# A change to a kernel

A Trainium2 kernel in raw Bass. Each change is traced through the code before it is run; then its result is given, and at the end why.

## The inputs

From the reference program:

~~~python
kernel_name = 'mk_adj_ffn_d2_adj_256_98c791'
~~~

The reference program's inputs, by name, type and shape:

~~~text
x: float32 [64, 256, 256]
adj: float32 [64, 256, 256]
nodemask: float32 [64, 256]
L0_gnn_W: float32 [256, 256]
L0_gnn_b: float32 [256]
L0_ffn_sW1: float32 [256, 256]
L0_ffn_sb1: float32 [256]
L0_ffn_sW2: float32 [256, 128]
L0_ffn_sb2: float32 [128]
L0_ffn_sW3: float32 [128, 256]
L0_ffn_sb3: float32 [256]
L0_ffn_eW1: float32 [4, 256, 128]
L0_ffn_eb1: float32 [4, 128]
L0_ffn_eW2: float32 [4, 128, 64]
L0_ffn_eb2: float32 [4, 64]
L0_ffn_eW3: float32 [4, 64, 256]
L0_ffn_eb3: float32 [4, 256]
L0_ffn_gW: float32 [256, 4]
L0_ffn_gb: float32 [4]
L1_gnn_W: float32 [256, 256]
L1_gnn_b: float32 [256]
L1_ffn_router_w: float32 [8, 256]
L1_ffn_w1: float32 [8, 256, 256]
L1_ffn_b1: float32 [8, 256]
L1_ffn_w2: float32 [8, 256, 256]
L1_ffn_b2: float32 [8, 256]
~~~

## The kernel

This version passes the check below. Parts that the changes do not touch are left out, as marked.

~~~python
from contextlib import ExitStack
import numpy as np
import concourse.bass as bass
from concourse import mybir
fp32 = mybir.dt.float32
f32r = mybir.dt.float32r
bf16 = mybir.dt.bfloat16
i32 = mybir.dt.int32
ALU = mybir.AluOpType
ACT = mybir.ActivationFunctionType
AX = mybir.AxisListType
P = 128
GRAPHS, N, D = 64, 256, 256
TOK = GRAPHS * N
T = 4
PT = T * P
PAIRS = GRAPHS // 2
RING = 4
KD = D // P
E0, E1 = 4, 8
EH1, EH2 = 128, 64
# ... lines 22 to 24 left out
CAP = TOK + P
# ... lines 26 to 30 left out
C_ID, C_TRI, C_SEL, C_MH, C_ML = 0, 128, 256, 512, 513
C_REV8, C_REV4, C_CAP, C_TOK, C_J, C_PAD = 514, 522, 526, 526 + R, 530 + R, 530 + R + NJ
C_POW = C_PAD + ROW
C_ALL = C_POW + PACK
# ... lines 35 to 62 left out
BANK, USE, HI_USE, USES, HI_USES = {}, {}, {}, [0] * 8, [0] * 8
for _j, _b in JOBS:
    USES[_b] += 1
    BANK[_j], USE[_j] = _b, USES[_b]
    if _j in SPLIT:
        HI_USES[_b] += 1
        HI_USE[_j] = HI_USES[_b]
W0 = {}
_at = 0
for _n, _c in [("g0", KD * D), ("g1", KD * D), ("sW1", KD * D), ("eW1", E0 * KD * EH1), ("sW2", KD * P), ("eW2", E0 * P),
               ("sW3", D), ("eW3", 2 * D), ("gW", KD * E0)]:
# ... lines 74 to 81 stand in the diff
    bias_parts = nc.dram_tensor("bias_parts", (2, 2 * E1, D), fp32, kind="Internal").ap()
    ctx = ExitStack()
    with ctx:
        def sem(name):
            return ctx.enter_context(nc.semaphore(name))
        def keep(name, shape, dt=fp32, stack=ctx):
            return stack.enter_context(nc.sbuf_tensor(name, shape, dt))
        cst = keep("cst", [P, C_ALL])
        ones_r = keep("ones_r", [P, PT], f32r)
        id_r = keep("id_r", [P, P], f32r)
        sel_r = keep("sel_r", [P, 2 * P], f32r)
        tri_b = keep("tri_b", [P, P], bf16)
# ... lines 94 to 104 stand in the diff
        minus_half = keep("minus_half", [P, 16])
# ... lines 106 to 112 left out
        idx = [keep(f"idx_{s}", [P, 2, T], i32) for s in range(2)]
# ... lines 114 to 120 stand in the diff
        otmp = keep("otmp", [16, D], fp32, stage_stack)
        mb_stage = keep("mb_stage", [2 * E1, D], fp32, stage_stack)
        mb_hi = keep("mb_hi", [2 * E1, D], f32r, stage_stack)
        mb_lo = keep("mb_lo", [2 * E1, D], f32r, stage_stack)
        stage_stack.close()
        A = ExitStack()
        def ka(name, shape, dt=fp32):
            return keep(name, shape, dt, A)
        xnY = ka("xnY", [P, T, D])
        xThY, xTlY = ka("xThY", [P, KD, PT], f32r), ka("xTlY", [P, KD, PT], f32r)
        ThY, TlY = ka("ThY", [P, T, D], f32r), ka("TlY", [P, T, D], f32r)
        xnB = ka("xnB", [P, T, D])
        xThB, xTlB = ka("xThB", [P, KD, PT], f32r), ka("xTlB", [P, KD, PT], f32r)
# ... lines 134 to 140 left out
        xThA, xTlA = ka("xThA", [P, KD, PT], f32r), ka("xTlA", [P, KD, PT], f32r)
# ... lines 142 to 154 left out
        ch = {n: ka("ch_" + n, [P, 2 * T, E1]) for n in ("lg", "key", "ex", "pr", "r1", "oh1", "r2", "oh2", "msk", "w", "c")}
# ... lines 156 to 165 left out
        def kc(name, shape, dt=fp32):
            return keep(name, shape, dt, C)
        WC = 2 * KD * D
# ... lines 169 to 186 left out
        ps = [ctx.enter_context(nc.psum_tensor(f"bank{b}", [P, 512], fp32)) for b in range(8)]
        bank_full = [sem(f"bank_full{b}") for b in range(8)]
        hi_done = [sem(f"hi_done{b}") for b in range(8)]
# ... lines 190 to 196 stand in the diff
        var_ready = {q: sem("var_ready" + q) for q in "0123"}
        rstd_ready = {q: sem("rstd_ready" + q) for q in "0123"}
        xn_ready = {q: sem("xn_ready" + q) for q in "0123"}
        nb_steps = sem("power_steps")
        scale_ready = sem("scale_ready")
        x1_ready, x3_ready = sem("x1_ready"), sem("x3_ready")
        shift_ready, exp_ready, diff_ready, exp2_ready, cb_ready = (sem(s) for s in ("shift_ready", "exp_ready", "diff_ready", "exp2_ready", "cb_ready"))
        gated, gh_ready = sem("gated"), sem("gh_ready")
        mask_ready, idx_ready = sem("mask_ready"), sem("idx_ready")
        choice_steps, dz_ready = sem("choice_steps"), sem("dz_ready")
        pow_ready = {q: sem("pow_ready" + q) for q in "0123"}
        st_ready, mv_ready = {q: sem("st_ready" + q) for q in "0123"}, {q: sem("mv_ready" + q) for q in "0123"}
        scattered = [sem(f"scattered{s}") for s in range(2)]
        last_scattered = [sem(f"last_scattered{r}") for r in range(2)]
        counts_ready, padded, table_ready = sem("counts_ready"), sem("padded"), sem("table_ready")
# ... lines 212 to 220 left out
        dve_setup, act_steps, a_done, b_steps, mb_steps = (sem(n) for n in ("dve_setup", "act_steps", "a_done", "b_steps", "mb_steps"))
        b1_clear = sem("b1_clear")
        mask_turned, mask_loaded, held = sem("mask_turned"), sem("mask_loaded"), sem("held")
        block = ctx.enter_context(nc.Block())
        def val(n, per, k):
            turn, a_turn, first = n
            return first * per + k if a_turn == 0 else turn * (a_turn * per) + (first * per + k)
# ... lines 228 to 232 left out
            return bass.ds(val(n, per, 0), count)
# ... lines 234 to 239 stand in the diff
            eng.sem_inc(held, 1)
# ... lines 241 to 289 left out
        def _(sp):
            sp.dma_start(cst[:, :], a["consts"]).then_inc(misc, 16)
            sp.dma_start(mask_rows[:, :], a["nodemask"]).then_inc(mask_loaded, 16)
# ... lines 293 to 310 stand in the diff
                rows = rows_of(n, PT, PT)
                sp.dma_start(x[slot(n)][:, :, :], a["x"][rows, :].rearrange("(t p) f -> p t f", p=P)).then_inc(x_loaded[slot(n)], 16)
            def load_adj(n):
# ... lines 314 to 327 stand in the diff
                for h in range(4):
                    experts = mstage[:, h * quarter * WC:(h + 1) * quarter * WC].rearrange("p (e w k n) -> p e w k n", e=quarter, w=2, k=KD)
                    for w, name in enumerate(("w1", "w2")):
                        for e in range(quarter):
                            sp.dma_start(experts[:, e, w, :, :], kp(a[name][h * quarter + e])).then_inc(mw_loaded[h], 16)
            def step(k):
# ... lines 334 to 343 left out
                if starts(k):
                    if active(d):
# ... lines 346 to 351 stand in the diff
                for row in loaded(mybir.EngineType.SP, cnt_i, r * E1, E1, E1 * CAP):
                    sp.dma_start(routed[r][bass.ds(row, P), :], fillers).then_inc(padded, 16)
# ... lines 354 to 358 left out
            sp.wait_ge(mb_kept, 2 * 16)
            sp.wait_ge(b1_clear, 1)
            for i, row in enumerate((0, 1)):
                sp.dma_start(b1r[row:row + 1, :].bitcast(fp32), bias_parts[i].rearrange("(a e) n -> a (e n)", a=1)).then_inc(m_loaded, 16)
            sp.wait_ge(padded, (R + E1) * 16)
# ... lines 364 to 378 left out
        def _(act):
            def freed(job, n, ins):
                ins.then_inc(bank_free[BANK[job]], 1)
            def full(job, n):
                act.wait_ge(bank_full[BANK[job]], val(n, USES[BANK[job]], USE[job]))
# ... lines 384 to 389 stand in the diff
                    t = 2 * gph + i
                    ins = nc.scalar.activation(dst[:, t, :], ps[BANK[job]][:, i * D:(i + 1) * D], ACT.Copy, scale=d[:, t:t + 1])
                ins.then_inc(hi_done[BANK[job]], 1)
            def expert_out(i, n):
                job = f"EP{i}"
                full(job, n)
                nc.scalar.activation(ef[:, i, :], ps[BANK[job]][:, :], ACT.Relu, bias=eb2[:, i:i + 1]).then_inc(bank_free[BANK[job]], 1)
            def conv_out(job, n, dst, gph, d):
# ... lines 398 to 401 left out
                ins.then_inc(bank_free[BANK[job]], 1)
            def norm(n, q, src, dst):
                act.wait_ge(rstd_ready[q], val(n, 1, 1))
                for t in range(T):
                    ins = nc.scalar.activation(dst[:, t, 0:D], src[:, t, :], ACT.Identity, scale=rs[q][:, t:t + 1], bias=rs[q][:, 12 + t:13 + t])
                ins.then_inc(xn_ready[q], 1)
            def degrees(n):
                act.wait_ge(adj_loaded[slot(n, 2)], adj_value(n))
# ... lines 410 to 418 stand in the diff
            def router_in(n, i):
                job = f"xT3k{i}"
                full(job, n)
                nc.scalar.activation(xT3[:, i, :], ps[BANK[job]][:, :], ACT.Copy).then_inc(bank_free[BANK[job]], 1)
            def weights_high(h):
                quarter = E1 // 4
                act.wait_ge(mw_loaded[h], 16 * 2 * quarter)
                cols = slice(h * quarter * WC, (h + 1) * quarter * WC)
                nc.scalar.activation(w1h[:, cols], mstage[:, cols], ACT.Copy).then_inc(mw_hi, 1)
            def step(k):
                a, b, c, d, nxt = k, ago(k, 1), ago(k, 2), ago(k, 3), ago(k, -1)
                A, B, C_, D_ = active(a), active(b), active(c), active(d)
                last = k[1] == 0 and k[2] == STEPS - 1
# ... lines 432 to 437 stand in the diff
                    act.wait_ge(scale_ready, val(a, 1, 1))
# ... lines 439 to 445 stand in the diff
                    high_scaled("T0g1", a, ThA, 1, dsc[slot(a)][:, 0, :])
# ... lines 447 to 458 left out
                if B or D_:
                    act.wait_ge(shift_ready, val(b, 1, 1))
                    nc.scalar.activation(ch["ex"][:, :, :], ch["key"][:, :, :], ACT.Exp).then_inc(exp_ready, 1)
                if last:
                    weights_high(2)
# ... lines 464 to 472 stand in the diff
                    high("S2", b, s2h[:, :], ACT.Relu)
                if B or D_:
                    act.wait_ge(diff_ready, val(b, 1, 1))
                    nc.scalar.activation(ch["pr"][:, 0:T, :], ch["w"][:, 0:T, :], ACT.Exp).then_inc(exp2_ready, 1)
# ... lines 477 to 488 left out
                if B:
                    full("CBT", b)
                    nc.scalar.activation(cbT[0:16, :], ps[BANK["CBT"]][0:16, :], ACT.Copy).then_inc(bank_free[BANK["CBT"]], 1)
# ... lines 492 to 494 left out
                if B:
                    expert_out(1, b)
                    for i in range(2):
                        act.wait_ge(gated, val(b, 2, i + 1))
                        nc.scalar.activation(gh[:, i, :], ps[BANK[f"G{i}"]][:, :], ACT.Copy).then_inc(gh_ready, 1)
# ... lines 500 to 505 stand in the diff
                if C_:
                    act.wait_ge(scattered[slot(c, 2)], scatter_value(c))
                    norm(c, "3", x[slot(c)], pay[slot(c, 2)])
            rows = bass.ds(0, PT)
# ... lines 510 to 535 stand in the diff
                act.wait_ge(rows_full, n + 1)
                nc.scalar.activation(gTh[v][:, :], ps[v][:, :], ACT.Copy).then_inc(gT_hi, 1)
            def gelu(t, u, later):
                n, v = unit_of(t, u, later), (u + later) % V2
                act.wait_ge(hid_full, n + 1)
                nc.scalar.activation(hf[v][:, :], ps[2 + v][:, :], ACT.Gelu).then_inc(hf_ready, 1)
            def hidden_high(t, u, later):
                n, v = unit_of(t, u, later), (u + later) % V2
                act.wait_ge(hidT_full, n + 1)
                nc.scalar.activation(hTh[v][:, :], ps[4 + v][:, :], ACT.Copy).then_inc(hT_hi, 1)
            def weighted(t, u, r):
                n, v, q = unit_of(t, u), u % V2, u % U
                act.wait_ge(out_full, n + 1)
                for i in range(UT):
                    half = ps[6 + v][:, i * D:(i + 1) * D]
# ... lines 551 to 571 left out
        def _(dve):
            V = nc.vector
            def low(job, n, dst, hi, op=None):
                dve.wait_ge(hi_done[BANK[job]], val(n, HI_USES[BANK[job]], HI_USE[job]))
                bank = ps[BANK[job]]
                if op is None:
                    ins = V.tensor_tensor(dst, bank[:, :], hi, ALU.subtract)
# ... lines 579 to 584 stand in the diff
                    t = 2 * gph + i
                    ins = V.scalar_tensor_tensor(out=dst[:, t, :], in0=ps[BANK[job]][:, i * D:(i + 1) * D], scalar=d[:, t:t + 1],
                                                 in1=hi[:, t, :].bitcast(fp32), op0=ALU.mult, op1=ALU.subtract)
                ins.then_inc(bank_free[BANK[job]], 1)
# ... lines 589 to 614 left out
            def choices(b, d, B, D_):
                k = [0]
                def after(ins):
                    k[0] += 1
                    ins.then_inc(choice_steps, 1)
# ... lines 620 to 622 left out
                b8 = lambda ap: ap.unsqueeze(2).to_broadcast([P, 2 * T, E1])
                F = slice(None)
                if B:
# ... lines 626 to 632 stand in the diff
                else:
                    V.sem_inc(choice_steps, 1)
                    k[0] += 1
                if D_:
                    job = "RL"
                    dve.wait_ge(bank_full[BANK[job]], val(d, USES[BANK[job]], USE[job]))
                    V.tensor_copy(ch["lg"][:, T:2 * T, :], ps[BANK[job]][:, 0:T * E1].rearrange("p (t e) -> p t e", t=T))\
                        .then_inc(bank_free[BANK[job]], 1)
                    dve.wait_ge(bank_free[BANK[job]], val(d, USES[BANK[job]], USE[job] + 1))
# ... lines 642 to 707 left out
                if D_:
# ... lines 709 to 726 left out
                    V.tensor_tensor(base[:, :], ps[BANK[job]][:, T * R:(T + 1) * R], base[:, :], ALU.add).then_inc(bank_free[BANK[job]], 1)
# ... lines 728 to 735 left out
                else:
# ... lines 737 to 745 stand in the diff
                    low(f"ATg{q}", n, flat(ATl, q), flat(ATh, q).bitcast(fp32))
            def weights_low(h):
                quarter = E1 * WC // 4
                dve.wait_ge(mw_hi, h + 1)
                cols = slice(h * quarter, (h + 1) * quarter)
                V.tensor_tensor(w1l[:, cols], mstage[:, cols], w1h[:, cols].bitcast(fp32), ALU.subtract).then_inc(mw_ready, 1)
            def step(k):
# ... lines 753 to 762 left out
                if A:
# ... lines 764 to 770 stand in the diff
                    low_scaled("T0g1", a, TlA, ThA, 1, dsc[slot(a)][:, 0, :])
                if B:
                    for m in range(2):
                        low(f"S1m{m}", b, hl[:, m, :], hh[:, m, :].bitcast(fp32), ALU.max)
                go()
                go()
# ... lines 777 to 783 stand in the diff
                        low(f"E1e{i}", b, hl[:, 2 + i, :], hh[:, 2 + i, :].bitcast(fp32), ALU.max)
# ... lines 785 to 796 left out
                for i in range(2):
                    if B:
                        low(f"E1e{2 + i}", b, hl[:, i, :], hh[:, i, :].bitcast(fp32), ALU.max)
                    go()
# ... lines 801 to 806 stand in the diff
                if starts(k):
                    scales(nxt)
                if B:
                    for i in range(2):
                        job = f"G{i}"
                        dve.wait_ge(bank_full[BANK[job]], val(b, USES[BANK[job]], USE[job]))
                        dve.wait_ge(bank_free[BANK[f"EP{i}"]], val(b, USES[BANK[f"EP{i}"]], USE[f"EP{i}"] + 1))
                        V.tensor_tensor(ps[BANK[job]][:, :], ps[BANK[job]][:, :], ef[:, i, :], ALU.mult).then_inc(gated, 1)
                    for i in range(2):
                        job = f"G{i}"
                        dve.wait_ge(gh_ready, val(b, 2, i + 1))
                        V.tensor_tensor(gl[:, i, :], ps[BANK[job]][:, :], gh[:, i, :].bitcast(fp32), ALU.subtract).then_inc(bank_free[BANK[job]], 1)
# ... lines 819 to 825 left out
                if B:
                    for q in range(2):
                        job = f"O1g{q}"
                        dve.wait_ge(bank_full[BANK[job]], val(b, USES[BANK[job]], USE[job]))
                        half = x[slot(b)][:, 2 * q:2 * q + 2, :].rearrange("p a b -> p (a b)")
                        V.tensor_tensor(half, half, ps[BANK[job]][:, :], ALU.add).then_inc(bank_free[BANK[job]], 1)
                    for q in range(2):
                        dve.wait_ge(bank_free[BANK[f"O1g{q}"]], val(b, USES[BANK[f"O1g{q}"]], USE[f"O1g{q}"] + 1))
            c0, n = W0["eW2"]
            V.memset(stage[:, c0:c0 + n], 0.0).then_inc(w_ready, 1)
            V.memset(bstage[:, :], 0.0)
            V.memset(ostage[:, :], 0.0).then_inc(w_ready, 1)
            V.memset(minus_half[:, :], -0.5)
            V.memset(ch["lg"][:, :, :], KEY_FLOOR)
            V.memset(ch["pr"][:, :, :], 0.0)
            V.memset(cbT[:, :].bitcast(fp32), 0.0)
# ... lines 842 to 847 stand in the diff
            V.memset(ones_r[:, :].bitcast(fp32), 1.0).then_inc(dve_setup, 1)
            dve.wait_ge(dve_setup, 2)
            dve.wait_ge(misc, 16)
# ... lines 851 to 856 left out
            V.tensor_copy(mask_cols[:, :], ps[0][:, 0:P]).then_inc(dve_setup, 1)
            dve.wait_ge(dve_setup, 3)
            for b in range(8):
                V.sem_inc(bank_free[b], 1)
            first = (None, 0, 0)
            dve.wait_ge(x_loaded[0], 16)
# ... lines 863 to 891 stand in the diff
            def b_step(ins):
# ... lines 893 to 937 left out
            def finish(t, u, r):
# ... lines 939 to 943 left out
                if r == 0:
                    for i in range(UT):
                        ins = V.scalar_tensor_tensor(out=ysb[q][:, i, :], in0=g[q][:, i, 0:D], scalar=g[q][:, i, D + 3:D + 4],
# ... lines 947 to 966 left out
        def _(pool):
# ... lines 968 to 979 left out
            def residual(n, name, add, ready):
                for q in range(2):
                    job = f"{name}g{q}"
                    pool.wait_ge(bank_free[BANK[job]], val(n, USES[BANK[job]], USE[job] + 1))
                    half = lambda b: b[:, 2 * q:2 * q + 2, :].rearrange("p a b -> p (a b)")
# ... lines 985 to 1037 left out
        def _(pe):
            mm, turn = nc.tensor.matmul, nc.tensor.transpose
# ... lines 1040 to 1046 left out
            def mm3(o, left, right, start, stop):
                mm(o, left[0], right[0], start=start, stop=False)
                mm(o, left[0], right[1], start=False, stop=False)
                return mm(o, left[1], right[0], start=False, stop=stop)
            def W(name, lo, cols):
                return w0(0, name, lo, cols), w0(1, name, lo, cols)
            def transposes(n, name, src, blocks=range(KD)):
                for k in blocks:
                    job = f"{name}k{k}"
                    free(job, n)
# ... lines 1057 to 1063 stand in the diff
                    job = f"{name}g{q}"
                    free(job, n)
# ... lines 1066 to 1075 stand in the diff
                    job = f"{name}g{q}"
                    free(job, n)
                    for i in range(2):
                        o = ps[BANK[job]][:, i * D:(i + 1) * D]
                        for jb in range(2):
                            cols = slice(i * P, (i + 1) * P)
# ... lines 1082 to 1087 left out
            def dense(n, job, weights, rights, bias):
                free(job, n)
                o = ps[BANK[job]][:, :]
                if bias is not None:
                    mm(o, brow[:, bias:bias + P], ones_r[:, :], start=True, stop=False)
                for k, (w, x_) in enumerate(zip(weights, rights)):
                    ins = mm3(o, w, x_, bias is None and k == 0, k == len(weights) - 1)
# ... lines 1095 to 1101 stand in the diff
                dense(n, f"EP{i}", [W("eW2", (2 * i + e) * P, P) for e in range(2)], [H[(2 * (i + 1) + e) % 4] for e in range(2)], None)
            H = [(hh[:, m, :], hl[:, m, :]) for m in range(4)]
# ... lines 1104 to 1106 left out
            def lead_adj(n):
                pe.wait_ge(adj_loaded[slot(n, 2)], adj_value(n))
                for q in range(2):
                    job = f"ATg{q}"
                    free(job, n)
                    for jb in range(2):
# ... lines 1113 to 1126 stand in the diff
                if D_:
# ... lines 1128 to 1134 stand in the diff
                    for i in range(KD):
                        read_out(f"xT1k{i}", b)
                    job = "GL"
                    free(job, b)
                    for t in range(T):
                        o = ps[BANK[job]][:, t * 2 * E0:(t + 1) * 2 * E0]
                        for i in range(KD):
                            cols = slice(t * P, (t + 1) * P)
                            mm(o, xThB[:, i, cols], gWp[:, i, :], start=(i == 0), stop=False)
                            ins = mm(o[:, 0:E0], xTlB[:, i, cols], gWp[:, i, 0:E0], start=False, stop=(i == KD - 1))
# ... lines 1145 to 1151 stand in the diff
                    for t in range(T):
                        for i in range(KD):
                            ins = mm(ps[BANK[job]][:, t * E1:(t + 1) * E1], xT3[:, i, t * P:(t + 1) * P], rW[:, i, :], start=(i == 0), stop=(i == KD - 1))
# ... lines 1155 to 1157 left out
                if C_:
                    pe.wait_ge(xn_ready["2"], val(c, 1, 1))
                    transposes(c, "xT2", xnY)
# ... lines 1161 to 1169 stand in the diff
                    experts_in(b, 3)
# ... lines 1171 to 1203 left out
                if B:
                    for i in range(2):
                        if i == 1 and starts(k):
                            lead_adj(nxt)
                        parts = [(q, ps[BANK[f"O1g{q}"]][:, i * D:(i + 1) * D], slice((2 * q + i) * P, (2 * q + i + 1) * P)) for q in range(2)]
# ... lines 1209 to 1213 left out
                        for e in range(2):
                            if i == 0:
                                read_out(f"G{e}", b)
                            for q, o, cols in parts:
                                ins = mm3(o, (gh[:, e, cols], gl[:, e, cols]), W("eW3", e * D, D), False, e == 1)
                                if e == 1 and i == 1:
                                    filled(f"O1g{q}", ins)
# ... lines 1221 to 1227 stand in the diff
                for i in range(UT):
# ... lines 1229 to 1231 left out
                ins.then_inc(full, 1)
# ... lines 1233 to 1238 left out
            def product(bank, w, h, l, experts, full, between=None):
                kept = None
                for i, e in enumerate(experts):
# ... lines 1242 to 1245 left out
                    for k in range(KD):
                        cols = slice((i * KD + k) * P, (i * KD + k + 1) * P)
# ... lines 1248 to 1314 left out
~~~

## The check

Each version is built for the chip and then run in the instruction-level simulator with its race detector on. The run must end, and the outputs must be finite and agree with the reference within bounds. A version can fail by a data race, a semaphore race, a deadlock, NaN or inf, wrong values, a read of memory that it has not written, or a refusal by the build. The simulator fills memory that was never written with NaN and refuses most reads of bytes that still belong to an earlier tile. The race detector takes semaphore waits and drains, with what follows from them, as order. Queue order serves between TensorE's matmuls and transposes, except in the row-tile case below; on another engine it does not order a compute instruction's write after an earlier compute instruction's read, whatever the distance. It also counts as data races, when nothing orders them, two engines on one PSUM bank and 32-partition quadrant, reads included; two matmuls from different row tiles of one tiling mode into one bank and quadrant; and two Pool instructions in which different Q7 cores both read or both write the same 16 partitions, the cores being counted from each operand's start partition. A wait on an engine's compute instruction covers its earlier compute instructions. Most reads of SBUF or PSUM bytes last written under another tensor's name are refused, padding included.

## Change 1, to the kernel above

~~~diff
--- before.py
+++ after.py
@@ -74,8 +74,10 @@
     W0[_n] = (_at, _c)
     _at += _c
 W0_COLS = _at
-B0 = {"g0": 0, "g1": D, "sb1": 2 * D, "eb1": 3 * D, "sb2": 3 * D + E0 * EH1}
-B0_COLS = 3 * D + E0 * EH1 + P
+B0 = {"g0": 0, "g1": D, "sb1": 2 * D, "gb": 3 * D, "eb1": 3 * D + E0, "sb2": 3 * D + E0 + E0 * EH1}
+FOLDED = B0["sb2"]
+B0_COLS = FOLDED + P
+LIFT = 1.0
 LOW_ROW = 32
 def build(nc, a, out):
     routed = [nc.dram_tensor(f"routed{r}", (E1 * CAP + E1 * P, ROW), fp32, kind="Internal").ap() for r in range(2)]
@@ -94,11 +96,10 @@
         ones_b = keep("ones_b", [P, P], bf16)
         w0h = keep("w0h", [P, W0_COLS], f32r)
         w0l = keep("w0l", [P, W0_COLS], f32r)
-        brow = keep("brow", [P, B0_COLS], f32r)
+        brow = keep("brow", [P, P], f32r)
         o_bias = keep("o_bias", [P, D], f32r)
         eb2 = keep("eb2", [P, 2])
         rW = keep("rW", [P, KD, E1])
-        gb = keep("gb", [P, E0])
         gWp = keep("gWp", [P, KD, 2 * E0], f32r)
         base = keep("base", [P, R])
         tok = keep("tok", [P, T])
@@ -114,7 +115,8 @@
         stage_stack = ExitStack()
         stage = keep("stage", [P, W0_COLS], fp32, stage_stack)
         bstage = keep("bstage", [P, B0_COLS], fp32, stage_stack)
-        btmp = keep("btmp", [P, B0_COLS], f32r, stage_stack)
+        btmp = keep("btmp", [P, P], f32r, stage_stack)
+        minus_ones = keep("minus_ones", [P, P], fp32, stage_stack)
         ostage = keep("ostage", [16, D], fp32, stage_stack)
         ohi = keep("ohi", [16, D], f32r, stage_stack)
         olo = keep("olo", [16, D], f32r, stage_stack)
@@ -190,7 +192,9 @@
         bank_free = [sem(f"bank_free{b}") for b in range(8)]
         w_loaded, w_hi, w_ready = sem("w_loaded"), sem("w_hi"), sem("w_ready")
         mb_kept = sem("mb_kept")
-        bias_loaded, o_copied = sem("bias_loaded"), sem("o_copied")
+        bias_loaded, rows_in = sem("bias_loaded"), sem("bias_rows_in")
+        fold_in = [sem(f"fold_in{i}") for i in range(3)]
+        fold_sum, folded = sem("fold_sum"), sem("folded")
         misc = sem("setup_steps")
         x_loaded, adj_loaded = [sem(f"x_loaded{s}") for s in range(RING)], [sem(f"adj_loaded{s}") for s in range(2)]
         deg_ready = sem("deg_ready")
@@ -234,6 +238,24 @@
         def w0(half, name, lo, cols):
             c0, _ = W0[name]
             return (w0h, w0l)[half][:, c0 + lo:c0 + lo + cols]
+        W0_SPLIT = (0, KD * D, W0["sW2"][0] - E0 * KD * EH1, W0["sW2"][0], W0_COLS)
+        part = lambda name: stage[:, W0[name][0]:W0[name][0] + W0[name][1]]
+        by_k = lambda name: part(name).rearrange("p (k n) -> p k n", k=KD)
+        by_expert = part("eW1").rearrange("p (e k n) -> p e k n", e=E0, k=KD)
+        bias_row = lambda name, n: bstage[:, B0[name]:B0[name] + n]
+        def fold_places(i):
+            return ([("g0", ps[4][:, 0:D])], [("g1", ps[5][:, 0:D]), ("sW1", ps[5][:, D:2 * D]), ("gW", ps[7][:, 0:E0])], [("eW1", ps[6][:, :])])[i]
+        BIAS_OF = {"g0": ("g0", D), "g1": ("g1", D), "sW1": ("sb1", D), "gW": ("gb", E0), "eW1": ("eb1", E0 * EH1)}
+        def fold_products(i):
+            for name, o in fold_places(i):
+                yield o, bias_row(*BIAS_OF[name]), [by_expert[:, :, k, :] if name == "eW1" else by_k(name)[:, k, :] for k in range(KD)]
+        def fold_views(i):
+            for name, o in fold_places(i):
+                if name == "eW1":
+                    for k in range(KD):
+                        yield by_expert[:, :, k, :], o.rearrange("p (e n) -> p e n", e=E0)
+                else:
+                    yield by_k(name), o.unsqueeze(1).to_broadcast([P, KD, BIAS_OF[name][1]])
         def b3(ap, n):
             return ap.unsqueeze(2).to_broadcast([P, T, n])
         def hold(eng):
@@ -293,18 +315,18 @@
             col = lambda name: stage[:, W0[name][0]:W0[name][0] + W0[name][1]]
             kp = lambda ap: ap.rearrange("(k p) n -> p k n", p=P)
             k2 = lambda ap, k: ap.rearrange("p (k n) -> p k n", k=k)
-            sp.dma_start(k2(col("g0"), KD), kp(a["g0W"])).then_inc(w_loaded, 16)
-            sp.dma_start(k2(col("g1"), KD), kp(a["g1W"])).then_inc(w_loaded, 16)
-            sp.dma_start(k2(col("sW1"), KD), kp(a["sW1"])).then_inc(w_loaded, 16)
+            sp.dma_start(k2(col("g0"), KD), kp(a["g0W"])).then_inc(fold_in[0], 16)
+            sp.dma_start(k2(col("g1"), KD), kp(a["g1W"])).then_inc(fold_in[1], 16)
+            sp.dma_start(k2(col("sW1"), KD), kp(a["sW1"])).then_inc(fold_in[1], 16)
+            sp.dma_start(k2(col("gW"), KD), kp(a["gW"])).then_inc(fold_in[1], 16)
+            for e in range(E0):
+                sp.dma_start(k2(col("eW1")[:, e * D:(e + 1) * D], KD), kp(a["eW1"][e])).then_inc(fold_in[2], 16)
             sp.dma_start(k2(col("sW2"), KD), kp(a["sW2"])).then_inc(w_loaded, 16)
             sp.dma_start(col("sW3"), a["sW3"]).then_inc(w_loaded, 16)
             sp.dma_start(k2(col("eW3"), 2), a["eW3"].rearrange("(b e) g o -> (e g) b o", b=2)).then_inc(w_loaded, 16)
-            sp.dma_start(k2(col("gW"), KD), kp(a["gW"])).then_inc(w_loaded, 16)
+            sp.wait_ge(w_ready, 1)
             for e in range(E0):
-                sp.dma_start(k2(col("eW1")[:, e * D:(e + 1) * D], KD), kp(a["eW1"][e])).then_inc(w_loaded, 16)
                 c0 = e * P + (e % 2) * EH2
-                if e == 0:
-                    sp.wait_ge(w_ready, 1)
                 sp.dma_start(col("eW2")[:, c0:c0 + EH2], a["eW2"][e]).then_inc(w_loaded, 16)
             sp.dma_start(rW[:, :, :], kp(a["rW"])).then_inc(w_loaded, 16)
             def load(n):
@@ -314,14 +336,15 @@
                 rows = rows_of(n, PT, PT)
                 sp.dma_start(adj[slot(n, 2)][:, :, :], a["adj"][rows, :].rearrange("(t p) f -> p t f", p=P)).then_inc(adj_loaded[slot(n, 2)], 16)
             fillers = cst[:, C_PAD:C_PAD + ROW]
-            sp.wait_ge(w_loaded, 16 * 16)
-            sp.wait_ge(misc, 16)
-            for r in range(2):
-                for e in range(E1):
-                    sp.dma_start(routed[r][E1 * CAP + e * P:E1 * CAP + (e + 1) * P, :], fillers).then_inc(padded, 16)
-            sp.wait_ge(mb_steps, 1)
-            for i, part in enumerate((mb_hi, mb_lo)):
-                sp.dma_start(bias_parts[i], part[:, :].bitcast(fp32)).then_inc(mb_kept, 16)
+            def spare_rows():
+                sp.wait_ge(misc, 16)
+                for r in range(2):
+                    for e in range(E1):
+                        sp.dma_start(routed[r][E1 * CAP + e * P:E1 * CAP + (e + 1) * P, :], fillers).then_inc(padded, 16)
+            def keep_biases():
+                sp.wait_ge(mb_steps, 1)
+                for i, part in enumerate((mb_hi, mb_lo)):
+                    sp.dma_start(bias_parts[i], part[:, :].bitcast(fp32)).then_inc(mb_kept, 16)
             def load_experts():
                 last, quarter = (None, 0, PAIRS - 1), E1 // 4
                 sp.wait_ge(bank_free[BANK["M1g1"]], val(last, USES[BANK["M1g1"]], USE["M1g1"] + 1))
@@ -346,6 +369,10 @@
                         sp.wait_ge(xn_ready["3"], val(d, 1, 1))
                         hold(sp)
                     load(nxt)
+                if k[1] == 0 and k[2] == 0:
+                    keep_biases()
+                if k[1] == 0 and k[2] == 1:
+                    spare_rows()
             over_steps(sp, step)
             sp.wait_ge(counts_ready, 1)
             def fill_up(r):
@@ -384,6 +411,9 @@
             def high(job, n, dst, func=ACT.Copy):
                 full(job, n)
                 nc.scalar.activation(dst, ps[BANK[job]][:, :], func).then_inc(hi_done[BANK[job]], 1)
+            def high_lifted(job, n, dst):
+                full(job, n)
+                nc.scalar.activation(dst, ps[BANK[job]][:, :], ACT.Copy, bias=LIFT).then_inc(hi_done[BANK[job]], 1)
             def high_scaled(job, n, dst, gph, d):
                 full(job, n)
                 for i in range(2):
@@ -410,9 +440,16 @@
                 for t in range(T):
                     ins = nc.scalar.activation(junk[:, t, :], adj[slot(n, 2)][:, t, :], ACT.Copy, accum_out=deg[:, t:t + 1])
                 ins.then_inc(deg_ready, 1)
+            def split_high(i):
+                lo, hi = W0_SPLIT[i:i + 2]
+                if i < 3:
+                    act.wait_ge(folded, i + 1)
+                else:
+                    act.wait_ge(w_loaded, 8 * 16)
+                nc.scalar.activation(w0h[:, lo:hi], stage[:, lo:hi], ACT.Copy).then_inc(w_hi, 1)
             def lead_rows(n):
                 for i in range(KD):
-                    high(f"xT0k{i}", n, xThA[:, i, :])
+                    high_lifted(f"xT0k{i}", n, xThA[:, i, :])
             def lead_adj(n):
                 for q in range(2):
                     high(f"ATg{q}", n, ATh[slot(n)][:, q, :, :].rearrange("p a b -> p (a b)"))
@@ -432,6 +469,7 @@
                 if k[1] == 0 and k[2] == 0:
                     act.wait_ge(x_loaded[0], 16)
                     norm(a, "0", x[0], xnA)
+                    split_high(0)
                     lead_rows(a)
                     lead_adj(a)
                 if A:
@@ -439,7 +477,7 @@
                     high_scaled("T0g0", a, ThA, 0, dsc[slot(a)][:, 0, :])
                 if B:
                     for i in range(KD):
-                        high(f"xT1k{i}", b, xThB[:, i, :])
+                        high_lifted(f"xT1k{i}", b, xThB[:, i, :])
                 if D_:
                     router_in(d, 0)
                 if A:
@@ -464,9 +502,12 @@
                 if A:
                     for q in range(2):
                         conv_out(f"M0g{q}", a, xnA, q, dsc[slot(a)][:, 0, :])
+                    if k[1] == 0 and k[2] == 0:
+                        for i in range(1, 4):
+                            split_high(i)
                 if C_:
                     for i in range(KD):
-                        high(f"xT2k{i}", c, xThY[:, i, :])
+                        high_lifted(f"xT2k{i}", c, xThY[:, i, :])
                 if B:
                     for i in range(2):
                         high(f"E1e{i}", b, hh[:, 2 + i, :], ACT.Relu)
@@ -500,6 +541,9 @@
                 if starts(k):
                     lead_rows(nxt)
                 if A:
+                    if k[1] == 0 and k[2] == 0:
+                        act.wait_ge(w_ready, 7)
+                        act.wait_ge(mb_kept, 2 * 16)
                     norm(a, "1", x[slot(a)], xnB)
                 if starts(k):
                     lead_adj(nxt)
@@ -510,26 +554,21 @@
             act.dma_start(adj[0][:, :, :], a["adj"][rows, :].rearrange("(t p) f -> p t f", p=P)).then_inc(adj_loaded[0], 16)
             act.dma_start(x[0][:, :, :], a["x"][rows, :].rearrange("(t p) f -> p t f", p=P)).then_inc(x_loaded[0], 16)
             act.wait_ge(w_ready, 2)
+            row_of = lambda src: (src if len(src.shape) == 1 else src.rearrange("e n -> (e n)")).rearrange("(a n) -> a n", a=1)
+            for name, src in (("g0", a["g0b"]), ("g1", a["g1b"]), ("sb1", a["sb1"]), ("gb", a["gb"]), ("eb1", a["eb1"])):
+                flat = row_of(src)
+                act.dma_start(bstage[0:1, B0[name]:B0[name] + flat.shape[1]], flat).then_inc(rows_in, 16)
             for row in (0, LOW_ROW):
-                for name, src in (("g0", a["g0b"]), ("g1", a["g1b"]), ("sb1", a["sb1"]), ("eb1", a["eb1"]), ("sb2", a["sb2"])):
-                    flat = src if len(src.shape) == 1 else src.rearrange("e n -> (e n)")
-                    n = flat.shape[0]
-                    act.dma_start(bstage[row:row + 1, B0[name]:B0[name] + n], flat.rearrange("(a n) -> a n", a=1)).then_inc(bias_loaded, 16)
+                act.dma_start(bstage[row:row + 1, FOLDED:FOLDED + P], row_of(a["sb2"])).then_inc(bias_loaded, 16)
             for r0 in (0, 4, 8):
                 act.dma_start(ostage[r0:r0 + 4, :], a["eb3"]).then_inc(bias_loaded, 16)
             for r0 in (12, 13):
                 act.dma_start(ostage[r0:r0 + 1, :], a["sb3"].rearrange("(a n) -> a n", a=1)).then_inc(bias_loaded, 16)
             for b in range(2):
                 act.dma_start(eb2[:, b:b + 1], a["eb2"].rearrange("e (g a) -> (e g) a", a=1)[b * P:(b + 1) * P, :]).then_inc(bias_loaded, 16)
-            act.dma_start(gb[:, :], a["gb"].rearrange("(a n) -> a n", a=1).to_broadcast([P, E0])).then_inc(bias_loaded, 16)
             for w, name in enumerate(("b1", "b2")):
                 act.dma_start(mb_stage[w * E1:(w + 1) * E1, :], a[name]).then_inc(bias_loaded, 16)
             degrees((None, 0, 0))
-            act.wait_ge(w_loaded, 16 * 16)
-            for i in range(4):
-                cols = slice(i * W0_COLS // 4, (i + 1) * W0_COLS // 4)
-                nc.scalar.activation(w0h[:, cols], stage[:, cols], ACT.Copy).then_inc(w_hi, 1)
-            act.wait_ge(mb_kept, 2 * 16)
             over_steps(act, step)
             def rows_high(t, u, later):
                 n, v = unit_of(t, u, later), (u + later) % V2
@@ -579,6 +618,10 @@
                 else:
                     ins = V.scalar_tensor_tensor(out=dst, in0=bank[:, :], scalar=0.0, in1=hi, op0=op, op1=ALU.subtract)
                 ins.then_inc(bank_free[BANK[job]], 1)
+            def low_lifted(job, n, dst, hi):
+                dve.wait_ge(hi_done[BANK[job]], val(n, HI_USES[BANK[job]], HI_USE[job]))
+                V.scalar_tensor_tensor(out=dst, in0=ps[BANK[job]][:, :], scalar=LIFT, in1=hi, op0=ALU.add, op1=ALU.subtract)\
+                    .then_inc(bank_free[BANK[job]], 1)
             def low_scaled(job, n, dst, hi, gph, d):
                 dve.wait_ge(hi_done[BANK[job]], val(n, HI_USES[BANK[job]], HI_USE[job]))
                 for i in range(2):
@@ -626,7 +669,7 @@
                     job = "GL"
                     dve.wait_ge(bank_full[BANK[job]], val(b, USES[BANK[job]], USE[job]))
                     gates = ps[BANK[job]][:, 0:T * 2 * E0].rearrange("p (t e) -> p t e", t=T)
-                    after(V.tensor_tensor(ch["lg"][:, 0:T, 0:E0], gates[:, :, 0:E0], gb[:, :].unsqueeze(1).to_broadcast([P, T, E0]), ALU.add))
+                    after(V.tensor_copy(ch["lg"][:, 0:T, 0:E0], gates[:, :, 0:E0]))
                     settle()
                     V.tensor_tensor(ch["lg"][:, 0:T, 0:E0], ch["lg"][:, 0:T, 0:E0], gates[:, :, E0:2 * E0], ALU.add).then_inc(bank_free[BANK[job]], 1)
                     dve.wait_ge(bank_free[BANK[job]], val(b, USES[BANK[job]], USE[job] + 1))
@@ -737,9 +780,41 @@
                     V.sem_inc(choice_steps, 14)
                     k[0] += 14
                 assert k[0] == CHOICE_STEPS, k[0]
+            def fold(i):
+                dve.wait_ge(fold_sum, i + 1)
+                for ins in [V.scalar_tensor_tensor(out=w, in0=sums, scalar=1.0 / (LIFT * D), in1=w, op0=ALU.mult, op1=ALU.add)
+                            for w, sums in fold_views(i)]:
+                    pass
+                ins.then_inc(folded, 1)
+            def split_low(i):
+                lo, hi = W0_SPLIT[i:i + 2]
+                dve.wait_ge(w_hi, i + 1)
+                V.tensor_tensor(w0l[:, lo:hi], stage[:, lo:hi], w0h[:, lo:hi].bitcast(fp32), ALU.subtract).then_inc(w_ready, 1)
+            def other_biases():
+                dve.wait_ge(bias_loaded, 16 * 11)
+                V.tensor_copy(brow[:, :], bstage[:, FOLDED:FOLDED + P]).then_inc(dve_setup, 1)
+                V.tensor_copy(ohi[:, :], ostage[:, :])
+                V.tensor_copy(mb_hi[:, :], mb_stage[:, :]).then_inc(dve_setup, 1)
+                dve.wait_ge(dve_setup, 5)
+                V.tensor_tensor(mb_lo[:, :], mb_stage[:, :], mb_hi[:, :].bitcast(fp32), ALU.subtract).then_inc(mb_steps, 1)
+                V.tensor_copy(btmp[LOW_ROW:LOW_ROW + 1, :], brow[LOW_ROW:LOW_ROW + 1, :].bitcast(fp32)).then_inc(dve_setup, 1)
+                V.tensor_tensor(olo[:, :], ostage[:, :], ohi[:, :].bitcast(fp32), ALU.subtract).then_inc(dve_setup, 1)
+                dve.wait_ge(dve_setup, 7)
+                V.tensor_tensor(brow[LOW_ROW:LOW_ROW + 1, :], bstage[LOW_ROW:LOW_ROW + 1, FOLDED:FOLDED + P], btmp[LOW_ROW:LOW_ROW + 1, :].bitcast(fp32),
+                                ALU.subtract)
+                V.tensor_scalar(otmp[:, :], ohi[:, :].bitcast(fp32), cst[0:16, C_MH:C_MH + 1], None, ALU.mult)
+                V.memset(o_bias[:, :].bitcast(fp32), 0.0).then_inc(dve_setup, 1)
+                dve.wait_ge(dve_setup, 8)
+                V.scalar_tensor_tensor(out=o_bias[0:16, :], in0=olo[:, :].bitcast(fp32), scalar=cst[0:16, C_ML:C_ML + 1], in1=otmp[:, :],
+                                       op0=ALU.mult, op1=ALU.add)
+            def gate_weights():
+                dve.wait_ge(w_ready, 6)
+                for half in range(2):
+                    ins = V.tensor_copy(gWp[:, :, half * E0:(half + 1) * E0], w0(half, "gW", 0, KD * E0).bitcast(fp32).rearrange("p (k e) -> p k e", k=KD))
+                ins.then_inc(w_ready, 1)
             def lead_rows(n):
                 for i in range(KD):
-                    low(f"xT0k{i}", n, xTlA[:, i, :], xThA[:, i, :].bitcast(fp32))
+                    low_lifted(f"xT0k{i}", n, xTlA[:, i, :], xThA[:, i, :].bitcast(fp32))
             def lead_adj(n):
                 flat = lambda t, q: t[slot(n)][:, q, :, :].rearrange("p a b -> p (a b)")
                 for q in range(2):
@@ -764,7 +839,7 @@
                     low_scaled("T0g0", a, TlA, ThA, 0, dsc[slot(a)][:, 0, :])
                 if B:
                     for i in range(KD):
-                        low(f"xT1k{i}", b, xTlB[:, i, :], xThB[:, i, :].bitcast(fp32))
+                        low_lifted(f"xT1k{i}", b, xTlB[:, i, :], xThB[:, i, :].bitcast(fp32))
                 if C_:
                     stats(c, "2", x[slot(c)])
                 if A:
@@ -777,7 +852,7 @@
                 go()
                 for i in range(KD):
                     if C_:
-                        low(f"xT2k{i}", c, xTlY[:, i, :], xThY[:, i, :].bitcast(fp32))
+                        low_lifted(f"xT2k{i}", c, xTlY[:, i, :], xThY[:, i, :].bitcast(fp32))
                     go()
                 for i in range(2):
                     if B:
@@ -801,6 +876,13 @@
                 go()
                 for _ in chain:
                     pass
+                if k[1] == 0 and k[2] == 0:
+                    for i in range(1, 3):
+                        fold(i)
+                    other_biases()
+                    for i in range(1, 4):
+                        split_low(i)
+                    gate_weights()
                 if A:
                     dve.wait_ge(x1_ready, val(a, 2, 2))
                     stats(a, "1", x[slot(a)])
@@ -842,6 +924,7 @@
             V.memset(ones_b[:, :], 1.0)
             V.memset(cb[:, :, :].bitcast(fp32), 0.0)
             V.memset(btmp[:, :].bitcast(fp32), 0.0)
+            V.memset(minus_ones[:, :], -1.0)
             V.memset(otmp[:, :], 1.0).then_inc(dve_setup, 1)
             dve.wait_ge(dve_setup, 1)
             V.memset(cb[:, :, 12:14].bitcast(fp32), 1.0)
@@ -863,29 +946,8 @@
             stats(first, "0", x[0])
             degree_factors(first)
             scales(first)
-            dve.wait_ge(bias_loaded, 16 * 20)
-            V.tensor_copy(brow[:, :], bstage[:, :]).then_inc(dve_setup, 1)
-            V.tensor_copy(ohi[:, :], ostage[:, :])
-            V.tensor_copy(mb_hi[:, :], mb_stage[:, :]).then_inc(dve_setup, 1)
-            dve.wait_ge(dve_setup, 5)
-            V.tensor_tensor(mb_lo[:, :], mb_stage[:, :], mb_hi[:, :].bitcast(fp32), ALU.subtract).then_inc(mb_steps, 1)
-            V.tensor_copy(btmp[LOW_ROW:LOW_ROW + 1, :], brow[LOW_ROW:LOW_ROW + 1, :].bitcast(fp32)).then_inc(dve_setup, 1)
-            V.tensor_tensor(olo[:, :], ostage[:, :], ohi[:, :].bitcast(fp32), ALU.subtract).then_inc(dve_setup, 1)
-            dve.wait_ge(dve_setup, 7)
-            V.tensor_tensor(brow[LOW_ROW:LOW_ROW + 1, :], bstage[LOW_ROW:LOW_ROW + 1, :], btmp[LOW_ROW:LOW_ROW + 1, :].bitcast(fp32), ALU.subtract)
-            V.tensor_scalar(otmp[:, :], ohi[:, :].bitcast(fp32), cst[0:16, C_MH:C_MH + 1], None, ALU.mult)
-            V.memset(o_bias[:, :].bitcast(fp32), 0.0).then_inc(dve_setup, 1)
-            dve.wait_ge(dve_setup, 8)
-            V.scalar_tensor_tensor(out=o_bias[0:16, :], in0=olo[:, :].bitcast(fp32), scalar=cst[0:16, C_ML:C_ML + 1], in1=otmp[:, :],
-                                   op0=ALU.mult, op1=ALU.add)
-            for i in range(4):
-                dve.wait_ge(w_hi, i + 1)
-                cols = slice(i * W0_COLS // 4, (i + 1) * W0_COLS // 4)
-                V.tensor_tensor(w0l[:, cols], stage[:, cols], w0h[:, cols].bitcast(fp32), ALU.subtract).then_inc(w_ready, 1)
-            dve.wait_ge(w_ready, 6)
-            for half in range(2):
-                ins = V.tensor_copy(gWp[:, :, half * E0:(half + 1) * E0], w0(half, "gW", 0, KD * E0).bitcast(fp32).rearrange("p (k e) -> p k e", k=KD))
-            ins.then_inc(w_ready, 1)
+            fold(0)
+            split_low(0)
             over_steps(dve, step)
             dve.wait_ge(idx_ready, PAIRS)
             k = [0]
@@ -1057,7 +1119,7 @@
                     for t in range(T):
                         ins = turn(ps[BANK[job]][:, t * P:(t + 1) * P], src[:, t, k * P:(k + 1) * P], ident)
                     filled(job, ins)
-            def linear(n, name, xt, h, l, w, bias, graphs=range(2)):
+            def linear(n, name, xt, h, l, w, graphs=range(2)):
                 if 0 in graphs:
                     read_out(f"{xt}k1", n)
                 for q in graphs:
@@ -1066,10 +1128,9 @@
                     for i in range(2):
                         t = 2 * q + i
                         o = ps[BANK[job]][:, i * D:(i + 1) * D]
-                        mm(o, ones_r[:, 0:P], brow[:, B0[bias]:B0[bias] + D], start=True, stop=False)
                         for k in range(KD):
                             cols = slice(t * P, (t + 1) * P)
-                            ins = mm3(o, (h[:, k, cols], l[:, k, cols]), W(w, k * D, D), False, k == KD - 1)
+                            ins = mm3(o, (h[:, k, cols], l[:, k, cols]), W(w, k * D, D), k == 0, k == KD - 1)
                     filled(job, ins)
             def conv(n, s, name, h, l, loops, graphs=range(2)):
                 for q in graphs:
@@ -1095,7 +1156,7 @@
                 filled(job, ins)
             def experts_in(n, i):
                 e_blocks = [W("eW1", i * D + k * EH1, EH1) for k in range(KD)]
-                dense(n, f"E1e{i}", e_blocks, [(xThB[:, k, :], xTlB[:, k, :]) for k in range(KD)], B0["eb1"] + i * EH1)
+                dense(n, f"E1e{i}", e_blocks, [(xThB[:, k, :], xTlB[:, k, :]) for k in range(KD)], None)
             def experts_mid(n, i):
                 for e in range(2):
                     read_out(f"E1e{2 * i + e}", n)
@@ -1113,14 +1174,25 @@
                         for i in range(2):
                             ins = turn(ps[BANK[job]][:, jb * N + i * P:jb * N + (i + 1) * P], adj[slot(n, 2)][:, 2 * q + i, jb * P:(jb + 1) * P], ident)
                     filled(job, ins)
+            def column_sums(i):
+                pe.wait_ge(fold_in[i], 16 * (1, 3, 4)[i])
+                sums = fold_products(i)
+                for o, bias, parts in sums:
+                    mm(o, ones_r[:, 0:P].bitcast(fp32), bias, start=True, stop=False)
+                    for k, part in enumerate(parts):
+                        ins = mm(o, minus_ones[:, :], part, start=False, stop=k == KD - 1)
+                ins.then_inc(fold_sum, 1)
             def step(k):
                 a, b, c, d, nxt = k, ago(k, 1), ago(k, 2), ago(k, 3), ago(k, -1)
                 A, B, C_, D_ = active(a), active(b), active(c), active(d)
                 if k[1] == 0 and k[2] == 0:
                     lead_rows(a)
                     lead_adj(a)
+                    pe.wait_ge(w_ready, 3)
+                if k[1] == 0 and k[2] == 1:
+                    pe.wait_ge(w_ready, 7)
                 if A:
-                    linear(a, "T0", "xT0", xThA, xTlA, "g0", "g0", (0,))
+                    linear(a, "T0", "xT0", xThA, xTlA, "g0", (0,))
                 if B:
                     pe.wait_ge(xn_ready["1"], val(b, 1, 1))
                     transposes(b, "xT1", xnB)
@@ -1128,7 +1200,10 @@
                     pe.wait_ge(xn_ready["3"], val(d, 1, 1))
                     transposes(d, "xT3", pay[slot(d, 2)], (0,))
                 if A:
-                    linear(a, "T0", "xT0", xThA, xTlA, "g0", "g0", (1,))
+                    linear(a, "T0", "xT0", xThA, xTlA, "g0", (1,))
+                if k[1] == 0 and k[2] == 0:
+                    column_sums(1)
+                    column_sums(2)
                 if D_:
                     transposes(d, "xT3", pay[slot(d, 2)], (1,))
                 if B:
@@ -1145,7 +1220,7 @@
                     filled(job, ins)
                     xT = [(xThB[:, i, :], xTlB[:, i, :]) for i in range(KD)]
                     for m in range(2):
-                        dense(b, f"S1m{m}", [W("sW1", i * D + m * P, P) for i in range(KD)], xT, B0["sb1"] + m * P)
+                        dense(b, f"S1m{m}", [W("sW1", i * D + m * P, P) for i in range(KD)], xT, None)
                 if D_:
                     job = "RL"
                     free(job, d)
@@ -1161,9 +1236,9 @@
                 if B:
                     experts_in(b, 0)
                     experts_in(b, 1)
-                    dense(b, "S2", [W("sW2", i * P, P) for i in range(KD)], H[0:2], B0["sb2"])
+                    dense(b, "S2", [W("sW2", i * P, P) for i in range(KD)], H[0:2], 0)
                 if C_:
-                    linear(c, "T1", "xT2", xThY, xTlY, "g1", "g1")
+                    linear(c, "T1", "xT2", xThY, xTlY, "g1")
                 if B:
                     experts_in(b, 2)
                     experts_mid(b, 0)
@@ -1221,7 +1296,9 @@
             pe.wait_ge(misc, 16)
             pe.wait_ge(mask_loaded, 16)
             turn(ps[0][:, 0:P], mask_rows[:, :], ident).then_inc(mask_turned, 1)
-            pe.wait_ge(w_ready, 7)
+            pe.wait_ge(rows_in, 5 * 16)
+            pe.wait_ge(dve_setup, 2)
+            column_sums(0)
             over_steps(pe, step)
             pe.wait_ge(table_ready, 1)
             def turned(bank, src, full):
~~~

### Trace

1. The hunks in order.
- Bias offsets: `gb` enters B0, `FOLDED = B0["sb2"]` = 768+4+512 = 1284, B0_COLS = 1412.
- Tensors: `brow` and `btmp` shrink to [P, P], `gb` goes, `minus_ones` comes.
- Semaphores: `rows_in`, three `fold_in`, `fold_sum`, `folded`.
- Helpers: W0_SPLIT and the fold views, on banks 4 to 7.
- SP: fold weights count on `fold_in`; spare rows and `bias_parts` move into steps 1 and 0.
- ACT: lifted transposes, `split_high`, waits before `norm "1"`, shorter bias loads.
- DVE: `low_lifted`, `fold`, `split_low`, `other_biases`, `gate_weights`; gate bias add becomes a copy.
- PE: `column_sums`, no bias matmul in `linear`, `None` bias in two `dense` calls, waits 3 and 7 on `w_ready`.

2. Does the algebra return the bias? The PSUM sum is b − colsum(W) on every partition: ones times `bstage`, whose row 0 holds b and whose other rows are zero there, then −1 times both halves. `fold` gives W' = W + (b − colsum)/256. Then (x+1)W' = xW + colsum + (b − colsum)(sum x + 256)/256. `norm` leaves rows with mean zero, so this is xW + b. The lifted transposes are xT0, xT1 and xT2, whose users are g0, g1, sW1, eW1 and gW, all folded. `router_in` for xT3 is not lifted and rW is not folded. `S2` keeps its bias from `brow[:, 0:P]`; index 0 is not `None`. Values agree.

3. Hi and lo: ACT writes round(ps + 1) by Copy with immediate bias; the Trainium skill (ScalarE page) gives out = func(scale*in + bias). DVE computes (ps + 1) − hi. The pair matches, with rounding near 2^-24.

4. Layout: g0 0..512, g1 to 1024, sW1 to 1536, eW1 to 2560, sW2 to 2816, eW2 to 3328, sW3 to 3584, eW3 to 4096, gW to 4104. W0_SPLIT = (0, 512, 1536, 2560, 4104). Part 3 contains gW, folded in `fold(1)`; ACT has already waited for `folded` 3 by part 2. eW1 is stored (e k n), and its `by_expert[:, :, k, :]` view is [P,4,128], matching the 512 columns of bank 6 and the (e n) order of eb1.

5. DMA counts. `fold_in`: 1, 3, 4, matching `16 * (1, 3, 4)[i]`. `w_loaded`: sW2, sW3, eW3, four eW2, rW = 8. `bias_loaded`: sb2 twice, ostage 3+2, eb2 2, b1/b2 2 = 11. `rows_in`: 5. All waits take the full count.

6. `w_ready`: memsets give 1 and 2, `split_low(0)` 3, parts 1 to 3 give 6, gate weights 7. PE waits 3 in step 0, where only g0 is used, and 7 in step 1, before gWp, brow, o_bias and rW. `dve_setup`: 3 after the mask, brow 4, mb_hi 5, btmp 6, olo 7, o_bias 8; each wait matches.

7. Who writes what `column_sums(0)` reads? `minus_ones` precedes the otmp memset (`dve_setup` 1) and `ones_r` makes 2, waited for. The bstage memset precedes `w_ready` 2, which ACT awaits before the row DMAs, and PE awaits `rows_in`. The later sb2 DMAs touch columns 1284 on, which PE does not read here. Both matmul operands are fp32. In bank 5 the sW1 group starts only after g1 is complete; its `start` clears bits, not data.

8. `fold` writes weights in place. PE's read is behind `fold_sum`, and ACT reads after `folded`. DVE's `split_low` waits `w_hi`, which follows `folded`, so its read after its own fold write is ordered by semaphores. One PSUM input and one SBUF input are legal on VectorE.

9. Does step 0 write over live staging? stage takes 16416 B, bstage 5648, btmp 512, minus_ones 512, seven rows of 1024: about 30256 B, plus small padding. Group A: xnY 0, xThY 4096, xTlY 8192, ThY 12288, TlY 16384, xnB 20480, xThB 24576, xTlB 28672, ending at 32768. All A buffers after xTlB lie clear of staging. The first printed write inside is ACT's `norm(a, "1", ..., xnB)`, after `w_ready` 7 and `mb_kept` 32. The first covers PE and DVE readers, the second the DMAs from mb_hi and mb_lo. The step 1 writers xThB and xTlB follow through transposes of xnB and `hi_done`.

10. Is there a cycle? ACT issues the row loads and degrees, then norm 0, then waits `folded` 1. DVE needs PE's `column_sums(0)`, which needs loads and memsets only. Then `w_hi` 1, `w_ready` 3, T0. PE issues sums 1 and 2 after T0 without waiting on ACT's later work. DVE folds after its chain; ACT supplies `w_hi` 2 to 4 after the M0 evacuations; DVE reaches 7; SP sends bias_parts after `mb_steps` 1; ACT then goes on. SP's `load(nxt)` comes first, into another ring slot. No printed cycle. Whether an unprinted DVE wait before `fold(1)` needs an ACT instruction after `split_high` cannot be read; lines 785-796 and 477-488 are left out.

11. Banks 4 to 7: is a step 0 job there? `column_sums` does no `free`, and `bank_free` was already raised once. `lead_rows` and `lead_adj` run before PE waits `w_ready` 3, so they must avoid bank 4. AT, T0, M0 and the next pair's leads must avoid 5 to 7 until the fold has read them. JOBS is left out, so no collision is shown. xT0's banks are drained by `read_out`; T0's may not be. This remains the weakest point.

12. Spare rows: written in step 1 behind `misc`. The spare rows stay 16 DMAs on `padded`, and the printed late wait `(R + E1) * 16` covers them. Their region starts at E1*CAP, above the per-expert areas, each CAP = TOK + P long. Closed for printed users.

13. Weighing: the counts, algebra, staging lifetime and own-engine hazards close. The riskiest new access is the unguarded use of banks 5 to 7 beside step 0's jobs, whose map is unseen; the riskiest printed one is xnB, with xThB and xTlB after it, over staging, closed by `act.wait_ge(w_ready, 7)` with `act.wait_ge(mb_kept, 2 * 16)`. The forecast is a pass, with a PSUM data race as the main remaining risk.

Verdict before the run: it passes the check (chance of passing: 72 in 100).

### Result

The version passed the check. It also gave the right result on a Trainium2 chip.

## Why change 1 passed

A near version failed with a semaphore race:

~~~text
SemaphoreRace: DVE (I-4686) waits for semaphore $128 bias_loaded >= 144, which can be met by Activation (I-2511) (incremented it to 16), Activation (I-2512) (incremented it to 32), Activation (I-2513) (incremented it to 48), Activation (I-2514) (incremented it to 64), Activation (I-2515) (incremented it to 80), Activation (I-2516) (incremented it to 96), Activation (I-2517) (incremented it to 112), Activation (I-2518) (incremented it to 128), Activation (I-2519) (incremented it to 144) and also by Activation (I-2513) (incremented it to 48), Activation (I-2514) (incremented it to 64), Activation (I-2515) (incremented it to 80), Activation (I-2516) (incremented it to 96), Activation (I-2517) ( [cut]
~~~

From that version to this one:

~~~diff
--- before.py
+++ after.py
@@ -792,5 +792,5 @@
                 V.tensor_tensor(w0l[:, lo:hi], stage[:, lo:hi], w0h[:, lo:hi].bitcast(fp32), ALU.subtract).then_inc(w_ready, 1)
             def other_biases():
-                dve.wait_ge(bias_loaded, 16 * 9)
+                dve.wait_ge(bias_loaded, 16 * 11)
                 V.tensor_copy(brow[:, :], bstage[:, FOLDED:FOLDED + P]).then_inc(dve_setup, 1)
                 V.tensor_copy(ohi[:, :], ostage[:, :])
~~~

The change moves the `g0`, `g1`, `sb1`, `eb1` and gate bias loads to `rows_in` and drops the `LOW_ROW` copies of the first four, so fewer DMAs count on `bias_loaded`: 11 where there were 20. ACT now issues 2 for `sb2`, 3 + 2 for `ostage`, 2 for `eb2` and 2 for `mb_stage`, which makes 11. `dve.wait_ge(bias_loaded, 16 * 11)` therefore needs every one of them before `brow`, `ohi` and `mb_hi` are copied from the staging tensors.

The near version waits for `16 * 9` = 144. Its message shows 144 met by I-2511 to I-2519, and also by a set that begins at I-2513. In that second set I-2511 and I-2512 are missing; by issue order they are likely the two `sb2` rows, which `brow` needs (the message does not name the buffers). The checker's rule between DMAs on one semaphore is that an increment which the wait did not count races when it is ordered neither after the wait nor after the increments that the wait counted; the printed code issues these 11 DMAs with no wait for any of them in between. The Trainium skill (DMA page) gives the ground: completion is not FIFO per issuing engine, and only the full count means that all data landed. With 11 of 11 required there is one set only. Whether the near version would read stale bias rows on a chip is not run.

The other re-split counts are full too: `fold_in` 1, 3 and 4, `rows_in` 5, `w_loaded` 8. The reuse of staging bytes by `xnB`, `xThB` and `xTlB` is held by `act.wait_ge(w_ready, 7)` and `act.wait_ge(mb_kept, 2 * 16)`.

The trace in hindsight. The forecast was right. Step 5 decided the point on which the near version fails: it counts 2 + 5 + 2 + 2 = 11 DMAs on `bias_loaded`, equal to the wait. The closing step ranked banks 5 to 7 and `xnB` as riskiest instead, so this wait was checked but not singled out.

The recount confirms 30256 bytes of staging, `xnB` at 20480, `w_ready` reaching 7 and `dve_setup` reaching 8.

Step 11 rested on the left-out job table, and step 10 on left-out DVE and ACT lines. Step 12's "covers them" also leans on `R`, whose value is not printed. The pass settles for the checker that banks 4 to 7 raise no race and that no cycle exists; the correct chip run agrees.

To carry over. When a change adds, drops or moves DMAs between semaphores, recount every DMA on each one and compare it with the wait: a wait for fewer than all those outstanding can be met by different sets, because DMA completions are not ordered by issue.
